# A change to a kernel

A Trainium2 kernel in raw Bass. Each change is traced through the code before it is run; then its result is given, and at the end why.

## The inputs

From the reference program:

~~~python
kernel_name = 'mk_gnn_ffn_d2_gnn_r8_1fa3ff'
~~~

The reference program's inputs, by name, type and shape:

~~~text
x: float32 [3750, 512]
src: int32 [60000]
dst: int32 [60000]
edge_type_8: int32 [60000]
edge_weight: float32 [60000]
L0_gnn_Wfc: float32 [8, 64, 512]
L0_gnn_Wa: float32 [8, 128]
L0_gnn_w1: float32 [256, 512]
L0_gnn_b1: float32 [256]
L0_gnn_w2: float32 [512, 256]
L0_gnn_b2: float32 [512]
L0_gnn_ln_g: float32 [512]
L0_gnn_ln_b: float32 [512]
L0_ffn_gate_weight: float32 [512, 16]
L0_ffn_w1: float32 [16, 512, 512]
L0_ffn_b1: float32 [16, 512]
L0_ffn_w2: float32 [16, 512, 512]
L0_ffn_b2: float32 [16, 512]
L1_gnn_W: float32 [512, 512]
L1_gnn_a_src: float32 [8, 64]
L1_gnn_a_dst: float32 [8, 64]
L1_gnn_et_emb: float32 [8, 8]
L1_gnn_ln_gamma: float32 [512]
L1_gnn_ln_beta: float32 [512]
L1_ffn_Wr: float32 [8, 512]
L1_ffn_br: float32 [8]
L1_ffn_W1: float32 [8, 512, 256]
L1_ffn_b1: float32 [8, 256]
L1_ffn_W2: float32 [8, 256, 512]
L1_ffn_b2: float32 [8, 512]
~~~

## The kernel

This version passes the check below. Parts that the changes do not touch are left out, as marked.

~~~python
from contextlib import ExitStack
import concourse.bass as bass
from concourse import mybir
F32 = mybir.dt.float32
BF16 = mybir.dt.bfloat16
I32 = mybir.dt.int32
ALU = mybir.AluOpType
ACT = mybir.ActivationFunctionType
AX = mybir.AxisListType.X
P = 128
N = 3750
D = 512
KC = D // P
NT = -(-N // P)
NPAD = NT * P
H, DH = 8, 64
E = 60000
CH = 16
GE = 256
J = GE // P
GC = 15
CL = GC * GE
EPAD = CH * CL
NG = EPAD // GE
NGR = -(-E // GE)
# ... lines 26 to 39 stand in the diff
OPEN = 4
SCALE_BLOCK = 16
SCALE_RING = 64
SLOTS = 8
LOOK = NT - SLOTS
RING = LOOK + 5
HD = D // 2
GP = NG // 2
WORD = 256
PAD_DST = NPAD - 1
EPS = 1e-5
BIG = 1.0e30
TB = 3
NB = NT // TB
BT = TB * P
DFF0 = 256
E0 = 16
CAP = N // E0 * 2
Q0 = 4
PQ = CAP // Q0
E1, DFF1 = 8, 256
F1 = DFF1 // P
# ... lines 62 to 68 stand in the diff
        self.eng, self.sem, self.base, self.k, self.i, self.per = eng, sem, 0, 0, None, 0
    def enter(self, i, per):
        self.base, self.k, self.i, self.per = self.base + self.k, 0, i, per
    def leave(self, rounds):
        assert self.k == self.per, (self.k, self.per)
        self.base, self.k, self.i = self.base + rounds * self.per, 0, None
    def __call__(self, ins):
        self.k += 1
        ins.then_inc(self.sem, 1)
        if self.i is None:
            self.eng.wait_ge(self.sem, self.base + self.k)
        else:
            self.eng.wait_ge(self.sem, self.i * self.per + (self.base + self.k))
def wait_here(eng, sem, value, passed):
    eng.wait_ge(sem, value)
    eng.sem_inc(passed, 1)
# ... lines 85 to 88 left out
def setup(k):
    nc = k.nc
    with ExitStack() as ctx:
        sem = lambda n: nc.alloc_semaphore(name="setup_" + n)
        sb = lambda n, s, d: ctx.enter_context(nc.sbuf_tensor("setup_" + n, s, d))
        consts_ready, chain_sem, pool_chain = sem("consts_ready"), sem("chain"), sem("pool_chain")
        gate_i = sb("gate_i", [P, 1], I32)
# ... lines 96 to 98 left out
        spread_at = sb("spread_at", [P, HT * H + P], F32)
        shifts = sb("shifts", [P, 30], I32)
        one_i = sb("one_i", [P, 30], I32)
        with nc.Block() as block:
            @block.gpsimd
            def _(pool):
# ... lines 105 to 107 left out
                g.iota(gate_i[:, :], pattern=[[0, 1]], base=0, channel_multiplier=1)
# ... lines 109 to 111 left out
                iota(spread_at[:, :], [[1, HT * H + P]], base=-HT * H)
                g.memset(one_i[:, :], 1)
                chain(g.iota(shifts[:, :], pattern=[[-1, 30]], base=29, channel_multiplier=0))
                pool.sem_inc(consts_ready, 1)
                g.memset(k.ones[:, :], 1.0)
                chain(g.memset(k.ident[:, :], 0.0))
                g.affine_select(out=k.ident[:, :], in_=k.ident[:, :], compare_op=ALU.not_equal, fill=1.0, base=0,
                                pattern=[[-1, P]], channel_multiplier=1)
                chain(g.memset(k.before[:, :], 1.0))
                g.affine_select(out=k.before[:, :], in_=k.before[:, :], compare_op=ALU.is_gt, fill=0.0, base=0,
                                pattern=[[1, P]], channel_multiplier=-1)
            @block.vector
            def _(dve):
                v = nc.vector
                chain = Chain(dve, chain_sem)
                v.memset(k.eps[:, :], EPS)
                v.memset(k.tiny[:, :], 1e-10)
                v.memset(k.zero_bf[:, :], 0.0)
                dve.wait_ge(consts_ready, 1)
# ... lines 131 to 137 stand in the diff
                v.tensor_scalar(k.valid[:, :], k.node[:, :], float(N), None, ALU.is_lt)
                chain(v.tensor_copy(pmod[:, :], pmod_i[:, :]))
                v.tensor_scalar(k.spread[:, :], spread_at[:, :], pmod[:, 0:1], None, ALU.is_equal)
                v.tensor_copy(k.kind[:, :], pmod[:, 0:1])
                v.tensor_copy(k.half_tile[:, 0:1], pmod[:, 1:2])
                v.tensor_scalar(k.half_tile[:, 1:2], pmod[:, 1:2], float(HT), None, ALU.add)
                v.tensor_scalar(k.head_sel[:, :], k.iota[:, 0:H], pmod[:, 0:1], None, ALU.is_equal)
                v.tensor_scalar(k.head_sel_t[:, :], q7[0:H, :], k.pid[0:H, 0:1], None, ALU.is_equal)
                v.tensor_scalar(k.chunk_sel[:, 1:CH + 1], k.iota[:, 0:CH], pmod[:, 1:2], None, ALU.is_equal)
def normalise(k, out, t):
    return k.nc.vector.tensor_scalar(out, k.x[:, t, :], k.mv[:, t, 0:1], k.rstd[:, bass.ds(t, 1)], ALU.subtract, ALU.mult)
def front(k, name, layer, I, w_dram, a_src_dram, a_dst_dram):
    nc = k.nc
    slope = 0.01 if layer == 0 else 0.2
    with ExitStack() as ctx:
        sem = lambda n: nc.alloc_semaphore(name=name + n)
        sb = lambda n, s, d: ctx.enter_context(nc.sbuf_tensor(name + n, s, d))
        e = sb("e", [P, CL], F32)
        d = sb("d", [P, CL], F32)
        edge = sb("edge", [P, 3, CL], F32)
        spread_out = k.alpha
        wide = sb("wide", [P, CL + 2], F32)
        TO = 16
        NOH = NG * J // TO
        bf_view = lambda at, n: e[:, at:at + n // 2].bitcast(BF16)
        oh_lo = bf_view(0, 2 * TO * P).rearrange("p (u t n) -> p u t n", u=2, t=TO)
        oh_hi = bf_view(TO * P, 2 * TO * NT).rearrange("p (u t n) -> p u t n", u=2, t=TO)
        dst_i, src_i = (e[:, TO * (P + NT) + n * NG * J:TO * (P + NT) + (n + 1) * NG * J].bitcast(I32) for n in range(2))
        part_i = d[:, 0:2 * NG * J].bitcast(I32).rearrange("p (a n) -> p a n", a=2)
        split = d[:, 2 * NG * J:3 * NG * J].bitcast(BF16).rearrange("p (a n) -> p a n", a=2)
        upper = d[:, 3 * NG * J:4 * NG * J]
        lo_hi = upper.bitcast(BF16).rearrange("p (a n) -> p a n", a=2)
        hist, first, dump, empty = (d[:, 4 * NG * J + n * NT:4 * NG * J + (n + 1) * NT] for n in range(4))
# ... lines 171 to 177 stand in the diff
        hn, a_b = (early[:, n * 2 * 2 * D:(n + 1) * 2 * 2 * D].bitcast(F32).rearrange("p (a d) -> p a d", a=2) for n in range(2))
        late_rows = edge[:, 2, 0:S].bitcast(BF16)
        row_slots = [a.rearrange("p (r n) -> p r n", r=2) for a in (early[:, :], late_rows)]
        onehot = w[:, :, :].rearrange("p c n -> p (c n)").bitcast(BF16).rearrange("p (u a n) -> p u a n", u=OH, a=2)
        masked = z
        hn_t = lambda c, at: (k.alpha[:, at] if c == KC - 1 else edge[:, c, at])
        bounds = edge[:, 0:2, :].rearrange("p a n -> p (a n)").bitcast(BF16).rearrange("p (a n) -> p a n", a=4)
        PREV, NEXT, TO_FIRST, TO_LAST = range(4)
        bn = sb("bn", [P, 2, SBT, 6], F32)
        table = sb("table", [P, 3, NT, H], BF16)
        s_src, s_dst_nodes = sb("s_src", [P, NT, H], F32), sb("s_dst", [P, NT, H], F32)
        room = d[:, KC * D:]
        rest = room[:, 0:NT * H].rearrange("p (t h) -> p t h", h=H)
        by_kind = room[:, NT * H:NT * H + P].rearrange("p (c h) -> p c h", h=H)
        et = room[:, NT * H + P:NT * H + P + H]
# ... lines 193 to 200 stand in the diff
        carry_sum = sb("carry_sum", [H, CH + 2], F32)
        flags = wide[:, 0:CL].bitcast(BF16).rearrange("p (a n) -> p a n", a=2)
        group_of = w[:, 0:2, 0:STEPS]
        if layer == 0:
            dst_rows = k.columns[0:GP, :, :].rearrange("p n j -> p (n j)")[:, 0:2 * GE].rearrange("p (a n) -> p a n", a=2)
        rows = sb("rows", [H, CH], F32)
        back = sb("back", [P, CH], F32)
        init = sb("init", [P, 1], F32)
        loaded, chain_sem, scan_chain = sem("loaded"), sem("chain"), sem("scan_chain")
        x_padded, x_loaded = sem("x_padded"), [sem(f"x_loaded{b}") for b in range(NT // SBT)]
        lists_loaded, dst_loaded, parts_ready, parts_stored = sem("lists_loaded"), sem("dst_loaded"), sem("parts_ready"), sem("parts_stored")
        filled, table_filled, onehots_made, onehots_used, hist_ready, ranks_ready, first_ready = (
            sem("filled"), sem("table_filled"), sem("onehots_made"), sem("onehots_used"), sem("hist_ready"), sem("ranks_ready"), sem("first_ready"))
        var_ready, std_ready, hn_ready, hn_turned, hn_t_ready = (
            sem("var_ready"), sem("std_ready"), sem("hn_ready"), sem("hn_turned"), sem("hn_t_ready"))
        wa_ready, scored, s_copied, s_stored, scattered, table_ready = (
            sem("wa_ready"), sem("scored"), sem("s_copied"), sem("s_stored"), sem("scattered"), sem("table_ready"))
        z_ready, z_copied, z_stored = sem("z_ready"), sem("z_copied"), [sem(f"z_stored{u}") for u in range(2)]
        gathered = [sem(f"gathered{n}") for n in range(GS * J)]
        turned, turn_copied = sem("turned"), sem("turn_copied")
        d_loaded = [sem(f"d_loaded{r}") for r in range(DR)]
        keys_loaded, tiles_loaded = ([sem(f"{n}_loaded{u}") for u in range(2)] for n in ("keys", "tiles"))
        onehot_ready, selected, mask_done, block_done = sem("onehot_ready"), sem("selected"), sem("mask_done"), sem("block_done")
        wide_loaded, bounds_ready, bounds_stored, bounds_loaded = (
            sem("wide_loaded"), sem("bounds_ready"), sem("bounds_stored"), sem("bounds_loaded"))
        kinds_loaded, kinds_ready, kinds_spread, mod_read = sem("kinds_loaded"), sem("kinds_ready"), sem("kinds_spread"), sem("mod_read")
        to_pe, from_pe, to_act, from_act = sem("to_pe"), sem("from_pe"), sem("to_act"), sem("from_act")
        back_pe, back_out, back_act = sem("back_pe"), sem("back_out"), sem("back_act")
        rows_loaded, columns_ready, columns_made, wide_read, flags_ready, logs_in, logs_out = (
            sem(n) for n in ("rows_loaded", "columns_ready", "columns_made", "wide_read", "flags_ready", "logs_in", "logs_out"))
# ... lines 231 to 239 stand in the diff
        MP = -(-CL // 512)
        piece = lambda m: slice(m * 512, min(CL, (m + 1) * 512))
        turns_at = TURNS_AT[layer]
        turn_order = [turns_at[m] for m in sorted(turns_at)]
        with nc.Block() as block:
            @block.sync
            def _(sp):
                def load_x(b):
                    rows = I["x"] if layer == 0 else k.x_rows
                    last = NT // SBT - 1
                    full = SBT - 1 if layer == 0 and b == last else SBT
                    sp.dma_start(k.x[:, b * SBT:b * SBT + full, :],
                                 rows[b * SBT * P:(b * SBT + full) * P, :].rearrange("(t p) d -> p t d", p=P)).then_inc(x_loaded[b], 16)
                    if layer == 0 and b == last:
                        sp.wait_ge(x_padded, 1)
                        sp.dma_start(k.x[0:N - (NT - 1) * P, NT - 1, :], rows[(NT - 1) * P:N, :]).then_inc(x_loaded[b], 16)
                load_x(0)
# ... lines 257 to 261 left out
                if layer == 0:
# ... lines 263 to 265 left out
                    sp.dma_start(k.src_chunks[:, :], I["src_chunks"][:, G0 * J * CH:]).then_inc(lists_loaded, 16)
                    sp.dma_start(dst_rows.bitcast(I32), I["dst_list"][1:1 + EPAD].rearrange("(a g n) -> g a n", a=2, n=GE)).then_inc(rows_loaded, 16)
# ... lines 268 to 271 left out
                for c in range(CH):
                    rows = slice(c * H, (c + 1) * H)
# ... lines 274 to 282 left out
                keys, tiles = (a.rearrange("(c f) -> c f", c=CH)[:, 0:S] for a in (k.src_key, k.src_tile))
                def load_rows(c):
                    if c >= 2:
                        sp.wait_ge(onehot_ready, (c - 1) * TBLK)
                    sp.dma_start(row_slots[c % 2][:, 0, :], keys[c].partition_broadcast(P)).then_inc(keys_loaded[c % 2], 16)
                    if c >= 2:
                        sp.wait_ge(mask_done, (c - 1) * TBLK)
                    sp.dma_start(row_slots[c % 2][:, 1, :], tiles[c].partition_broadcast(P)).then_inc(tiles_loaded[c % 2], 16)
# ... lines 291 to 297 left out
                    if layer == 0 and n == 10:
                        sp.wait_ge(parts_stored, 32)
                        load_rows(0)
                    sp.wait_ge(z_copied, n + 1)
                    sp.dma_start(k.z_rows.rearrange("(t p) d -> t p d", p=P)[n], z[:, n % 2, :]).then_inc(z_stored[n % 2], 16)
                sp.wait_ge(z_ready, NT)
                load_rows(1)
                load_rows(2)
                load_rows(3)
                if layer == 1:
                    sp.dma_start(bounds, k.run_bounds.rearrange("a p n -> p a n")).then_inc(bounds_loaded, 16)
                for c in range(4, CH):
                    load_rows(c)
                if layer == 0:
                    sp.wait_ge(bounds_ready, 4)
                    sp.dma_start(k.run_bounds.rearrange("a p n -> p a n"), bounds).then_inc(bounds_stored, 16)
            @block.gpsimd
            def _(pool):
                def pick(i):
                    for j in range(J):
                        for c in range(CH):
                            n = (i * J + j) * CH + c
                            at = (i * J + j) * P + c * H
                            pool.indirect_dma_start(picked[:, at:at + H], None, k.src_scores[:, :],
                                                    bass.IndirectOffsetOnAxis(k.src_chunks[:, n:n + 1], 0)).then_inc(gathered[i * J + j], 16)
                if layer == 0:
                    nc.gpsimd.memset(k.x[:, NT - 1, :], 0.0).then_inc(x_padded, 1)
                    nc.gpsimd.memset(z[:, :, :], -BIG).then_inc(filled, 1)
                    pool.wait_ge(lists_loaded, 32)
                if layer == 0:
                    pool.wait_ge(s_stored, 16)
                else:
                    pool.wait_ge(s_copied, 2)
                for i in range(PICKS_BEFORE[layer]):
                    pick(i)
                if layer == 0:
                    pool.wait_ge(first_ready, 1)
                    pool.wait_ge(table_filled, 16)
                for n in range(NT):
                    pool.indirect_dma_start(k.first_scores[:, :], bass.IndirectOffsetOnAxis(k.first_edge[:, n:n + 1], 0),
                                            s_dst_nodes[:, n, :], None).then_inc(scattered, 16)
                if layer == 1:
                    pool.wait_ge(s_stored, 16)
                for i in range(PICKS_BEFORE[layer], GS):
                    pick(i)
            @block.vector
            def _(dve):
# ... lines 345 to 383 left out
                for part in range(3):
                    ins = v.tensor_copy(table[:, part], left)
                    if part < 2:
                        chain(ins)
                        chain(v.tensor_tensor(rest[:, :, :], left, table[:, part], ALU.subtract))
# ... lines 389 to 391 left out
                def make_bounds(step):
                    if step == 0:
                        dve.wait_ge(wide_loaded, 16 * CH)
                        chain(v.tensor_tensor(bounds[:, PREV, :], dst[:, 0:CL], dst[:, 1:CL + 1], ALU.is_equal))
                    elif step == 1:
                        chain(v.tensor_tensor(bounds[:, NEXT, :], dst[:, 2:CL + 2], dst[:, 1:CL + 1], ALU.is_equal))
# ... lines 398 to 408 left out
                if layer == 0:
                    dve.wait_ge(dst_loaded, 32)
                    v.tensor_single_scalar(part_i[:, 0, :], src_i, P - 1, ALU.bitwise_and)
                    v.tensor_scalar(upper, src_i, float(HT * P), None, ALU.is_ge)
                    chain(v.tensor_single_scalar(part_i[:, 1, :], src_i, 7, ALU.logical_shift_right))
                    v.scalar_tensor_tensor(split[:, 0, :], upper, float(P), part_i[:, 0, :], ALU.mult, ALU.add)
                    chain(v.scalar_tensor_tensor(split[:, 1, :], upper, -float(HT), part_i[:, 1, :], ALU.mult, ALU.add))
# ... lines 416 to 419 left out
                    lanes = k.ps[7][:, 0:P]
                    chain(v.tensor_copy(lanes, k.iota))
                    for b in range(NOH):
                        if b >= 2:
                            dve.wait_ge(onehots_used, b - 1)
                        at = slice(b * TO, b * TO + TO)
                        v.tensor_tensor(oh_lo[:, b % 2], bcast_last(lo_hi[:, 0, at], P), lanes.unsqueeze(1).to_broadcast([P, TO, P]), ALU.is_equal)
                        v.tensor_tensor(oh_hi[:, b % 2], bcast_last(lo_hi[:, 1, at], NT), lanes[:, 0:NT].unsqueeze(1).to_broadcast([P, TO, NT]),
                                        ALU.is_equal).then_inc(onehots_made, 1)
# ... lines 429 to 431 left out
                    v.tensor_scalar(empty, hist, 0.0, None, ALU.is_equal)
# ... lines 433 to 443 left out
                else:
                    dve.wait_ge(kinds_loaded, 16 * CH + 16)
                    v.tensor_tensor(by_kind[:, :, :], et[:, :].unsqueeze(1).to_broadcast([P, CH, H]), bcast_last(k.chunk_sel[:, 1:CH + 1], H), ALU.mult)
                    chain(v.tensor_scalar(e[:, :], e[:, :].bitcast(I32), k.kind[:, 0:1], None, ALU.is_equal))
# ... lines 448 to 456 left out
                if layer == 0:
                    v.memset(ck, 0.0)
                    v.tensor_scalar(freed, k.steps[:, :], 1.0, None, ALU.add)
                    chain(v.tensor_scalar(g256, k.steps[:, :], float(GE), float(GE), ALU.mult, ALU.add))
                for m in range(PICKS + 1):
                    if layer == 0 and 4 <= m < 4 + NT - 1:
                        count_ends(m - 4)
                    if layer == 0 and m == 4 + NT:
                        chain(v.tensor_copy(kg[0:1, 0:NT - 1], kt[0:1, 0:NT - 1]))
                        chain(v.tensor_tensor(kt[:, 0:NT - 1], kt[:, 0:NT - 1], k.tile_iota[:, 0:NT - 1], ALU.add))
                    if layer == 0 and 5 + NT <= m < 5 + NT + NT - 1:
                        count_steps(m - 5 - NT)
                    if layer == 0 and m >= 3 and m % 10 == 3:
                        make_bounds(m // 10)
                    if m < PICKS:
                        c, b = m // TBLK, m % TBLK
                        if b == 0:
                            dve.wait_ge(keys_loaded[c % 2], c // 2 * 16 + 16)
# ... lines 475 to 481 stand in the diff
                        if b == 0:
                            dve.wait_ge(tiles_loaded[c % 2], c // 2 * 16 + 16)
# ... lines 484 to 491 stand in the diff
                    v.tensor_scalar(base_row[0:1, :], ck[0:1, :], -float(P), None, ALU.mult)
                    v.tensor_scalar(k.tile_end[:, :], kt[0:1, 0:NT - 1], 1.0, None, ALU.add)
                    v.tensor_copy(k.group_freed[:, :], freed[0:1, 0:NGR])
                    chain(v.tensor_tensor(steps_f, k.steps[:, :], ck, ALU.subtract))
                    for a in range(2):
                        ins = v.tensor_scalar(group_of[0:GP, a, :], steps_f[0:GP, :], -float(a * GP), k.pid[0:GP, 0:1], ALU.add, ALU.is_equal)
                    ins.then_inc(columns_ready, 1)
                    chain(v.scalar_tensor_tensor(cmp[0:1, :], ck[0:1, :], float(WORD), steps_f[0:1, :], ALU.mult, ALU.add))
                    v.tensor_scalar(k.step_word[:, :], cmp[0:1, :], float(WORD + 1), None, ALU.add)
            @block.tensor
            def _(pe):
                def turn(n):
                    pe.wait_ge(hn_ready, n + 1)
                    if n >= 2:
                        pe.wait_ge(hn_t_ready, n - 1)
# ... lines 507 to 509 left out
                def score(g):
# ... lines 511 to 514 left out
                    for c in range(KC):
                        mm = nc.tensor.matmul(k.ps[2 + g % 2][0:2 * H, 0:len(tiles) * P], wa[:, c, :], hn_t(c, slice(tiles[0] * P, (tiles[-1] + 1) * P)),
                                              start=(c == 0), stop=(c == KC - 1))
                    mm.then_inc(scored, 1)
                def turn_scores(g):
                    pe.wait_ge(s_taken, g + 1)
                    for j, n in enumerate(group_tiles(g)):
                        mm = nc.tensor.transpose(k.ps[5][:, n * 2 * H:(n + 1) * 2 * H], s_t[:, g % 2, j * P:(j + 1) * P], k.ident[0:2 * H, 0:2 * H])
# ... lines 523 to 540 left out
                for n in range(NT):
                    if n + LEAD < NT:
                        turn(n + LEAD)
                    if n % SG == SG - 1 or n == NT - 1:
                        score(n // SG)
                        if n >= SG:
                            turn_scores(n // SG - 1)
                turn_scores(NSG - 1)
                for n in range(NT):
                    if n >= 2:
                        pe.wait_ge(z_copied, n - 1)
                    for c in range(KC):
                        mm = nc.tensor.matmul(k.ps[3 + n % 2][:, :], hn_t(c, slice(n * P, (n + 1) * P)), w[:, c, :], start=(c == 0), stop=(c == KC - 1))
# ... lines 554 to 569 left out
                parts = table[:, :, :, :].rearrange("p s (a t) h -> p s a (t h)", a=2)
                def turn_block(m):
                    kind, n = turn_order[m]
                    if kind == "g":
                        for j in range(J):
                            pe.wait_ge(gathered[n * J + j], 16 * CH)
                    else:
                        pe.wait_ge(d_loaded[n % DR], (n // DR + 1) * 32)
                    if m >= 1:
                        pe.wait_ge(turn_copied, m)
                    for j in range(J):
                        block_in = picked[:, picked_at(n, j)] if kind == "g" else g_d[:, n % DR, j, :]
                        mm = nc.tensor.transpose(k.ps[0][:, j * P:(j + 1) * P], block_in, k.ident[:, :])
                    mm.then_inc(turned, 1)
                for m in range(PICKS + 1):
                    if m < PICKS:
# ... lines 586 to 594 stand in the diff
                        turn_block(turn_order.index(turns_at[m]))
                    if m >= 1:
# ... lines 597 to 603 stand in the diff
                    for j in range(J):
                        out = k.ps[5 + j][:, 0:STEPS]
                        for a in range(2):
                            nc.tensor.matmul(out, dst_rows[:, a, j * P:(j + 1) * P], group_of[0:GP, a, :], start=(a == 0), stop=False)
                        mm = nc.tensor.matmul(out, k.ones[0:1, :], base_row[0:1, :], start=False, stop=True)
                    mm.then_inc(columns_made, 1)
            @block.scalar
            def _(act):
                first = k.first_scores[0:EPAD].rearrange("(c g j p) h -> g j p c h", c=CH, g=GC, j=J)
                def root(b):
                    act.wait_ge(var_ready, b + 1)
                    nc.scalar.activation(std[:, b * SBT:(b + 1) * SBT], k.mv[:, b * SBT:(b + 1) * SBT, 1], ACT.Sqrt, bias=k.eps[:, 0:1]).then_inc(std_ready, 1)
                def load_dst(n):
                    for j in range(J):
                        act.dma_start(g_d[:, n % DR, j, :].rearrange("p (c h) -> p c h", c=CH), first[n, j]).then_inc(d_loaded[n % DR], 16)
                def take_scores(g):
# ... lines 620 to 625 left out
                    nc.scalar.copy(s_t[:, g % 2, 0:w_], k.ps[2 + g % 2][0:2 * H, 0:w_]).then_inc(s_taken, 1)
                root(0)
                root(1)
                for n in range(NT):
                    at = slice(n * P, (n + 1) * P)
# ... lines 631 to 634 left out
                    nc.scalar.copy(edge[:, :, at], turned_x[:, 0:KC - 1, :])
                    nc.scalar.copy(k.alpha[:, at], turned_x[:, KC - 1, :]).then_inc(hn_t_ready, 1)
                    if n >= LEAD and (n - LEAD) % SG == SG - 1:
                        take_scores((n - LEAD) // SG)
                for g in range((NT - LEAD) // SG, NSG):
                    take_scores(g)
                for n in range(NT):
# ... lines 642 to 646 left out
                    nc.scalar.copy(z[:, n % 2, :], k.ps[3 + n % 2][:, :]).then_inc(z_copied, 1)
                act.wait_ge(z_ready, NT)
                if layer == 0:
                    act.wait_ge(first_ready, 1)
                else:
                    act.wait_ge(mod_read, MP)
                for m, (kind, n) in enumerate(turn_order):
                    if (kind, n) == ("d", 0):
                        act.wait_ge(scattered, 16 * NT)
                        for r in range(DR):
                            load_dst(r)
                    act.wait_ge(turned, m + 1)
                    out = d[:, block_cols(n)] if kind == "d" else e[:, block_cols(G0 + n)]
                    nc.scalar.copy(out, k.ps[0][:, 0:GE]).then_inc(turn_copied, 1)
                    if kind == "d" and n + DR < GC:
# ... lines 662 to 668 stand in the diff
        av = k.alpha[:, :].rearrange("p (c g j h) -> p c g j h", c=CH, g=GC, j=J)
        TURNS = GC * J
        TG = 4
        TGS = -(-TURNS // TG)
        TR = 4
        turns_of = lambda u: range(u * TG, min(TURNS, (u + 1) * TG))
        backwards_of, values_of = (False, False, True, False, True), (0, 0, 1, 2, 1)
        ag = av.rearrange("p c g j h -> p (g j) c h")
        def take_back(copy, u):
            own = turns_of(u)
            return copy(ag[:, own.start:own.stop, :, :], k.ps[2 + u % TR][:, 0:len(own) * P].rearrange("p (n c h) -> p n c h", c=CH, h=H))
        with nc.Block() as block:
            @block.sync
            def _(sp):
                sp.wait_ge(bounds_stored if layer == 0 else bounds_loaded, 16)
            @block.vector
            def _(dve):
# ... lines 686 to 745 left out
                for n in range(PIECES):
                    at = slice(n * PW, (n + 1) * PW)
# ... lines 748 to 755 left out
                for n in range(PIECES):
                    at = slice(n * PW, (n + 1) * PW)
                    v.scalar_tensor_tensor(total[:, at], far[:, at], init[:, 0:1], total[:, at], ALU.add, ALU.max).then_inc(logs_in, 1)
                for n in range(PIECES):
                    at = slice(n * PW, (n + 1) * PW)
# ... lines 761 to 767 left out
            def _(act):
# ... lines 769 to 773 left out
                for a, kind in enumerate((PREV, TO_FIRST)):
                    ins = nc.scalar.activation(flags[:, a, :], bounds[:, kind, :], ACT.Relu, bias=k.ones[:, 0:1])
                ins.then_inc(flags_ready, 1)
                for n in range(PIECES):
                    at = slice(n * PW, (n + 1) * PW)
                    act.wait_ge(to_act, n + 1)
                    nc.scalar.activation(spread_out[:, at], e[:, at], ACT.Exp).then_inc(from_act, 1)
                for n in range(PIECES):
                    at = slice(n * PW, (n + 1) * PW)
                    act.wait_ge(logs_in, n + 1)
                    shift = dict(bias=k.tiny[:, 0:1]) if layer == 1 else {}
                    nc.scalar.activation(spread_out[:, at], spread_out[:, at], ACT.Ln, **shift).then_inc(logs_out, 1)
                for n in range(PIECES):
                    at = slice(n * PW, (n + 1) * PW)
                    act.wait_ge(to_act, PIECES + n + 1)
                    nc.scalar.activation(e[:, at], e[:, at], ACT.Exp).then_inc(from_act, 1)
                for u in range(1, TGS, 2):
                    act.wait_ge(back_pe, turns_of(u)[-1] + 1)
                    take_back(nc.scalar.copy, u).then_inc(back_act, 1)
# ... lines 793 to 808 left out
def aggregate(k, name, layer):
    nc = k.nc
    with ExitStack() as ctx:
        sem = lambda n: nc.alloc_semaphore(name=name + n)
        sb = lambda n, s, d: ctx.enter_context(nc.sbuf_tensor(name + n, s, d))
        zg = sb("zg", [P, SLOTS, J, D], F32)
        onehot = sb("onehot", [P, RING, J, P], F32)
# ... lines 816 to 822 left out
        lanes = k.banks[:, OPEN + 1, 0:P]
        scales = k.banks[:, 6:8, :].rearrange("p b n -> p (b n)")
        slot = lambda g: (g + 1) % SLOTS
        with nc.Block() as block:
            @block.scalar
            def _(act):
                chain = Chain(act, act_chain)
                bank = lambda t: k.banks[:, (t + 1) % OPEN, :]
                def begin(t):
                    if layer == 0:
                        nc.scalar.copy(bank(t), k.zero_bf[:, 0:1].to_broadcast([P, D])).then_inc(zeroed, 1)
# ... lines 834 to 845 left out
                for t in range(NT):
# ... lines 847 to 850 left out
                    sums = dict(accum_out=total[:, t:t + 1]) if layer == 1 else {}
                    nc.scalar.activation(k.acc_all[:, t, :], bank(t), ACT.Copy, **sums).then_inc(evicted, 1)
# ... lines 853 to 857 left out
                if layer == 1:
                    nc.scalar.activation(squares, squares, ACT.Sqrt, bias=k.eps[:, 0:1], scale=1.0 / D).then_inc(std_ready, 1)
# ... lines 860 to 875 left out
            def _(dve):
# ... lines 877 to 881 left out
                def make_onehot(n):
                    if n >= RING:
                        dve.wait_ge(summed, n - RING + 1)
                    v.tensor_tensor(onehot[:, n % RING, :, :], lanes.unsqueeze(1).to_broadcast([P, J, P]), bcast_last(k.columns[:, n, :], P),
                                    ALU.is_equal).then_inc(onehot_ready, 1)
                if layer == 1:
                    v.scalar_tensor_tensor(shift, k.mv[:, :, 0], -1.0, k.rstd[:, :], ALU.mult, ALU.mult).then_inc(shift_ready, 1)
                v.tensor_copy(lanes, k.iota).then_inc(lanes_copied, 1)
# ... lines 890 to 914 left out
            def _(pe):
# ... lines 916 to 926 left out
                for n in range(STEPS):
# ... lines 928 to 930 left out
                    for j in range(J):
                        mm = nc.tensor.matmul(k.banks[:, bass.ds(bank, 1), :].rearrange("p a n -> p (a n)"), onehot[:, n % RING, j, :],
# ... lines 933 to 945 left out
        ins = v.bn_stats(stat[:, j, :], src[:, j, :])
    chain(ins)
    for j in range(TB):
        ins = v.bn_aggr(mv[:, j, :], stat[:, j, :])
# ... lines 950 to 953 left out
        ins = v.scalar_tensor_tensor(res[:, j, :], res[:, j, :], mv[:, j, 0:1], gain, ALU.subtract, ALU.mult)
# ... lines 955 to 959 left out
        ins = v.scalar_tensor_tensor(xt, res[:, j, :], std[:, j:j + 1], xt, ALU.mult, ALU.add)
# ... lines 961 to 963 left out
def renew(k, dve, chain, n, std2, std2_ready, shift, x_ready):
    v = k.nc.vector
    b = slice(n * TB, (n + 1) * TB)
# ... lines 967 to 969 left out
def root(k, act, out, var, var_ready, ready, n):
    act.wait_ge(var_ready, n + 1)
    k.nc.scalar.activation(out, var, ACT.Sqrt, bias=k.eps[:, 0:1]).then_inc(ready, 1)
# ... lines 973 to 976 left out
        ins = k.nc.scalar.activation(xn[:, j, :], k.x[:, t, :], ACT.Identity, bias=shift[:, t:t + 1], scale=k.rstd[:, t:t + 1])
    ins.then_inc(xn_ready, 1)
def finish_layer0(k, I):
    nc = k.nc
    name = "fin0_"
    with ExitStack() as ctx:
        sem = lambda n: nc.alloc_semaphore(name=name + n)
        sb = lambda n, s, d: ctx.enter_context(nc.sbuf_tensor(name + n, s, d))
# ... lines 985 to 1009 left out
        with nc.Block() as block:
            @block.sync
            def _(sp):
# ... lines 1013 to 1016 left out
                for n, a in enumerate(("L0_gnn_b2", "L0_gnn_ln_g", "L0_gnn_ln_b")):
# ... lines 1018 to 1063 left out
            def _(act):
# ... lines 1065 to 1073 left out
                def take(turned, n, out, at):
                    for j in range(TB):
                        act.wait_ge(turned, n * TB + (j + 1))
                        nc.scalar.copy(out[:, :, j * P:(j + 1) * P], k.ps[(at + j) % 2][:, :].rearrange("p (c n) -> p c n", c=KC)).then_inc(turn_copied, 1)
# ... lines 1078 to 1123 left out
            def _(pe):
                def turn(ready, turned, n, src, at):
                    pe.wait_ge(ready, n + 1)
                    for j in range(TB):
# ... lines 1128 to 1131 left out
                        mm.then_inc(turned, 1)
# ... lines 1133 to 1178 left out
def finish_layer1(k, I):
    nc = k.nc
    name = "fin1_"
    with ExitStack() as ctx:
        sem = lambda n: nc.alloc_semaphore(name=name + n)
        sb = lambda n, s, d: ctx.enter_context(nc.sbuf_tensor(name + n, s, d))
# ... lines 1185 to 1198 left out
        with nc.Block() as block:
            @block.sync
            def _(sp):
                for n, a in enumerate(("L1_gnn_ln_gamma", "L1_gnn_ln_beta")):
# ... lines 1203 to 1232 left out
            def _(act):
# ... lines 1234 to 1238 left out
                def take(n):
                    if n > 0:
                        act.wait_ge(scored, n)
                    for j in range(TB):
                        act.wait_ge(x_turned, n * TB + (j + 1))
                        nc.scalar.copy(x_t[:, :, j * P:(j + 1) * P], k.ps[j][:, :].rearrange("p (c n) -> p c n", c=KC)).then_inc(turn_copied, 1)
# ... lines 1245 to 1278 left out
def choose_tokens(k, I):
    nc = k.nc
    name = "choose_"
    with ExitStack() as ctx:
        sem = lambda n: nc.alloc_semaphore(name=name + n)
        sb = lambda n, s, d: ctx.enter_context(nc.sbuf_tensor(name + n, s, d))
# ... lines 1285 to 1306 left out
        with nc.Block() as block:
# ... lines 1308 to 1316 left out
            def _(dve):
# ... lines 1318 to 1355 left out
                chain(v.tensor_tensor(sel[:, 1, :, :], aff[:, :, :], level, ALU.is_equal))
# ... lines 1357 to 1375 left out
                v.tensor_copy(vals[:, :, :, 0], k.pid[:, 0:1].unsqueeze(2).to_broadcast([P, E0, NT]))
                v.tensor_copy(vals[:, :, :, 1], k.tile_iota[:, :].unsqueeze(1).to_broadcast([P, E0, NT]))
                for part in range(3):
                    chain(v.tensor_copy(vals[:, :, :, 2 + part], aff[:, :, :]))
                    chain(v.tensor_tensor(aff[:, :, :], aff[:, :, :], vals[:, :, :, 2 + part], ALU.subtract))
# ... lines 1381 to 1384 left out
                v.tensor_tensor(in_quarter[:, :, :, :].rearrange("p e t q -> p (e t) q"), bcast_last(flat(tmp_q), Q0),
                                k.iota[:, 0:Q0].unsqueeze(1).to_broadcast([P, W, Q0]), ALU.is_equal)
# ... lines 1387 to 1405 left out
def experts0(k, I):
# ... lines 1407 to 1410 left out
    with ExitStack() as ctx:
        sem = lambda n: nc.alloc_semaphore(name=name + n)
        sb = lambda n, s, d: ctx.enter_context(nc.sbuf_tensor(name + n, s, d))
# ... lines 1414 to 1423 left out
        part = sb("part", [PQ, 2, Q0], F32)
        chain_sem, turned, xg_t_ready, h_ready, h_done, y_ready, y_done = (
            sem(n) for n in ("chain", "turned", "xg_t_ready", "h_ready", "h_done", "y_ready", "y_done"))
# ... lines 1427 to 1432 left out
        assert F == Q0 and U == 2 and LISTING * U + AHEAD0 == E0 - 1
# ... lines 1434 to 1437 left out
        with nc.Block() as block:
# ... lines 1439 to 1472 left out
            def _(dve):
                v = nc.vector
                chain = Chain(dve, chain_sem)
                def place_list(n, b):
                    at = k.place[:, :, :].rearrange("p e t -> p (e t)")[:, bass.ds(n * NT, NT)]
                    v.tensor_tensor(placed[:, b], bcast_last(at, PQ), k.iota_bf[:, 0:PQ].unsqueeze(1).to_broadcast([P, NT, PQ]),
                                    ALU.is_equal).then_inc(placed_ready, 1)
                def read_list(n, b):
                    dve.wait_ge(list_copied, n + 1)
                    at = bass.ds(n * Q0, Q0)
                    v.tensor_tensor(part[:, 1, :], listed[:, b, :, 4], listed[:, b, :, 3], ALU.add)
                    chain(v.scalar_tensor_tensor(part[:, 0, :], listed[:, b, :, 1], float(P), listed[:, b, :, 0], ALU.mult, ALU.add))
                    v.tensor_tensor(gates[:, at], part[:, 1, :], listed[:, b, :, 2], ALU.add)
                    chain(v.tensor_copy(tokens[:, at], part[:, 0, :]))
# ... lines 1487 to 1521 left out
            def _(act):
                def take(n):
                    for q in range(Q0):
                        act.wait_ge(turned, n * Q0 + (q + 1))
                        nc.scalar.copy(xg_t[:, :, q * PQ:(q + 1) * PQ],
                                       k.ps[q][:, 0:KC * PQ].rearrange("p (c n) -> p c n", c=KC)).then_inc(xg_t_ready, 1)
                def take_list(n, bank, b):
                    act.wait_ge(list_summed, n + 1)
                    nc.scalar.copy(listed[:, b, :, :].rearrange("p q f -> p (q f)"), k.ps[bank][0:PQ, 0:Q0 * 5]).then_inc(list_copied, 1)
# ... lines 1531 to 1548 left out
            def _(pe):
                def turn(n, u, i, h_count):
                    pe.wait_ge(gathered[u], i * (16 * Q0) + 16 * Q0)
                    for q in range(Q0):
# ... lines 1553 to 1558 left out
                        mm.then_inc(turned, 1)
# ... lines 1560 to 1598 left out
        sb = lambda n, s, d: ctx.enter_context(nc.sbuf_tensor("exp0_" + n, s, d))
# ... lines 1600 to 1605 left out
def route1(k, I):
    nc = k.nc
    name = "route1_"
    with ExitStack() as ctx:
        sem = lambda n: nc.alloc_semaphore(name=name + n)
        sb = lambda n, s, d: ctx.enter_context(nc.sbuf_tensor(name + n, s, d))
# ... lines 1612 to 1644 left out
        with nc.Block() as block:
# ... lines 1646 to 1659 left out
            def _(dve):
# ... lines 1661 to 1686 left out
                for s in range(2):
                    ins = v.tensor_tensor(oh[:, s, :, :], expert, bcast_last(top_f[:, s, :], E1), ALU.is_equal)
# ... lines 1689 to 1720 left out
                chain(v.tensor_tensor(high, bcast_last(slot_bf[:, 1, :], MT), k.iota_bf[:, 0:MT].unsqueeze(1).to_broadcast([P, W2, MT]), ALU.is_equal))
                chain(v.tensor_scalar(named[:, :, 0, :], high, k.pid[:, 0:1], None, ALU.mult))
# ... lines 1723 to 1726 left out
                for b in range(PIECES):
                    at = slice(b * WB, (b + 1) * WB)
                    if b >= LOWS:
                        dve.wait_ge(low_taken, b - LOWS + 1)
                    v.tensor_tensor(low[:, b % LOWS, :, :], bcast_last(slot_bf[:, 0, at], P), k.iota_bf[:, :].unsqueeze(1).to_broadcast([P, WB, P]),
                                    ALU.is_equal).then_inc(low_ready, 1)
# ... lines 1733 to 1757 left out
def experts1(k, I):
    nc = k.nc
    name = "exp1_"
    with ExitStack() as ctx:
        sem = lambda n: nc.alloc_semaphore(name=name + n)
        sb = lambda n, s, d: ctx.enter_context(nc.sbuf_tensor(name + n, s, d))
# ... lines 1764 to 1769 left out
        turned, x_t_ready, g_ready, h_ready, gelu_done, h_turned, h_t_ready, y_ready, y_done, y_free, y_stored, passed = (
            sem(n) for n in ("turned", "x_t_ready", "g_ready", "h_ready", "gelu_done", "h_turned", "h_t_ready",
# ... lines 1772 to 1774 left out
        with nc.Block() as block:
# ... lines 1776 to 1786 left out
            def _(pool):
                for n in range(MT):
                    if n >= TB:
                        pool.wait_ge(turned, n + 1)
# ... lines 1791 to 1793 left out
            def _(dve):
                v = nc.vector
                def take(i):
                    for j in range(TB):
                        dve.wait_ge(turned, i * TB + (j + 1 + TB))
# ... lines 1799 to 1828 left out
            def _(pe):
                def turn(i):
                    for j in range(TB):
# ... lines 1832 to 1835 left out
                        mm.then_inc(turned, 1)
# ... lines 1837 to 1861 left out
                pe.sem_inc(turned, TB)
# ... lines 1863 to 1870 left out
        sb = lambda n, s: ctx.enter_context(nc.sbuf_tensor("exp1_" + n, s, F32))
# ... lines 1872 to 1875 left out
def combine1(k, out):
    nc = k.nc
    name = "combine_"
    with ExitStack() as ctx:
        sem = lambda n: nc.alloc_semaphore(name=name + n)
        sb = lambda n, s, d: ctx.enter_context(nc.sbuf_tensor(name + n, s, d))
# ... lines 1882 to 1922 left out
def build(nc, I, out):
    k = Core()
    k.nc = nc
    with ExitStack() as ctx:
        sb = lambda n, s, d: ctx.enter_context(nc.sbuf_tensor(n, s, d))
        k.banks = ctx.enter_context(nc.psum_tensor("bank", [P, 8, 512], F32))
        k.ps = [k.banks[:, b, :] for b in range(8)]
        dram = lambda n, s, d=F32: nc.dram_tensor(n, s, d, kind="Internal").ap()
        k.src_key = dram("src_key", (EPAD,), BF16)
        k.src_tile = dram("src_tile", (EPAD,), BF16)
        k.run_bounds = dram("run_bounds", (4, P, CL), BF16)
        k.z_rows = dram("z_rows", (NPAD, D))
        k.src_scores = dram("src_scores", (NPAD, H))
        k.first_scores = dram("first_scores", (EPAD + NPAD, H))
        k.x_rows = dram("x_rows", (NPAD, D))
        k.hn_rows = dram("hn_rows", (NPAD, D))
        k.slot_out = dram("slot_out", ((MT + 2) * P, D))
        k.x = sb("x", [P, NT, D], F32)
        k.ident = sb("ident", [P, P], F32)
        k.ones = sb("ones", [P, P], F32)
        k.before = sb("before", [P, P], F32)
        k.steps = sb("steps", [P, STEPS], F32)
        k.iota = k.steps[:, 0:P]
        k.iota_bf = sb("iota_bf", [P, P], BF16)
# ... lines 1947 to 1969 stand in the diff
        k.rstd = sb("rstd", [P, NT], F32)
        k.weights = sb("weights", [P, NT, 2], F32)
        k.token_slots = sb("token_slots", [P, NT + CB, 2], I32)
        k.slot_tokens = sb("slot_tokens", [P, MT], I32)
        k.tile_expert = sb("tile_expert", [1, MT], I32)
        k.slot_token = k.slot_tokens[0:PQ, 0:E0 * Q0].rearrange("p (e q) -> p e q", e=E0)
        k.slot_gate = sb("slot_gate", [PQ, E0, Q0], F32)
        def stage(run, *args):
            with nc.cleanup_on_exit():
                run(k, *args)
        stage(setup)
        for layer in range(2):
            w, a_src, a_dst = (("L0_gnn_WfcT", "L0_gnn_a_src", "L0_gnn_a_dst"), ("L1_gnn_WT", "L1_gnn_a_src", "L1_gnn_a_dst"))[layer]
            with ExitStack() as gnn:
                k.alpha = gnn.enter_context(nc.sbuf_tensor(f"alpha{layer}", [P, NG * J * H], F32))
# ... lines 1985 to 1996 left out
def kernel(**inputs):
# ... lines 1998 to 2004 left out
    by_group = lambda v: v.reshape(CH, GC, J, P).transpose(3, 0, 1, 2).reshape(P, -1)
    by_chunk = lambda v: v.reshape(CH, GC, J, P).transpose(3, 1, 2, 0).reshape(P, -1)
# ... lines 2007 to 2027 left out
    I = {n: nc.dram_tensor("in_" + n, v.shape, mb.dt.from_np(v.dtype), kind="ExternalInput").ap() for n, v in arrays.items()}
    out = nc.dram_tensor("out_x", (N, D), F32, kind="ExternalOutput").ap()
# ... lines 2030 to 2032 left out
~~~

## The check

Each version is built for the chip and then run in the instruction-level simulator with its race detector on. The run must end, and the outputs must be finite and agree with the reference within bounds. A version can fail by a data race, a semaphore race, a deadlock, NaN or inf, wrong values, a read of memory that it has not written, or a refusal by the build. The simulator fills memory that was never written with NaN and refuses most reads of bytes that still belong to an earlier tile.

## Change 1, to the kernel above

~~~diff
--- before.py
+++ after.py
@@ -26,14 +26,15 @@
 SB = 2 * GE
 TBLK = 5
 HD = D // 2
-GS = GC - 2 * TBLK
+GS = GC - 2 * TBLK + 1
+PB = GC - GS
 SBT = 6
 LEAD = 4
 DR = 5
 PICKS = CH * TBLK
 PICKS_BEFORE = (3, 0)
-TURNS_AT = ({**{28 + 3 * n: ("d", n) for n in range(GC - 1)}, 72: ("d", GC - 1), **{m: ("g", i) for i, m in enumerate((4, 9, 14, 45, 65))}},
-            {**{4 + 4 * n: ("d", n) for n in range(GC - 1)}, 78: ("d", GC - 1), **{m: ("g", i) for i, m in enumerate((2, 7, 21, 37, 53))}})
+TURNS_AT = ({**{28 + 3 * n: ("d", n) for n in range(GC - 1)}, 72: ("d", GC - 1), **{m: ("g", i) for i, m in enumerate((4, 9, 14, 45, 60, 70))}},
+            {**{4 + 4 * n: ("d", n) for n in range(GC - 1)}, 78: ("d", GC - 1), **{m: ("g", i) for i, m in enumerate((2, 7, 21, 37, 53, 74))}})
 OH = 4
 HT = NT // 2
 STEPS = NGR + NT - 1
@@ -62,7 +63,7 @@
 MT = (2 * N + E1 * (P - 1)) // P
 CB = 6
 NEVER = 9999.0
-assert TBLK * 2 + GS == GC and all(len(a) == GC + GS for a in TURNS_AT) and HT * H <= P and HT * 2 == NT
+assert PB == 2 * TBLK - 1 and all(len(a) == GC + GS for a in TURNS_AT) and HT * H <= P and HT * 2 == NT
 assert NT % TB == 0 and MT % TB == 0 and NT % CB == 0 and NGR < WORD and GP <= P and J == 2 and PQ * Q0 == CAP and NG >= NGR and P * CH * GC * J == EPAD
 class Chain:
     def __init__(self, eng, sem):
@@ -131,7 +132,6 @@
                 v.tensor_single_scalar(pmod_i[:, 0:1], gate_i[:, :], H - 1, ALU.bitwise_and)
                 chain(v.tensor_single_scalar(pmod_i[:, 1:2], gate_i[:, :], 3, ALU.logical_shift_right))
                 v.tensor_copy(k.iota_bf[:, :], k.iota)
-                v.tensor_copy(k.pid[:, :], gate_i[:, :])
                 v.tensor_copy(k.lanes[:, 0:1], gate_i[:, :])
                 v.tensor_scalar(k.lanes[:, 1:2], k.node[:, 0:1], float(P), None, ALU.add)
                 v.tensor_tensor(k.bits[:, :], one_i[:, :], shifts[:, :], ALU.logical_shift_left)
@@ -171,7 +171,9 @@
         ck, cmp, freed, steps_f = (k.alpha[:, n * STEPS:(n + 1) * STEPS] for n in range(4))
         base_row = k.alpha[:, 4 * STEPS:5 * STEPS]
         kt, kg, g256 = k.alpha[:, 6 * STEPS:6 * STEPS + NT], k.alpha[:, 6 * STEPS + NT:6 * STEPS + 2 * NT], k.alpha[:, 7 * STEPS:8 * STEPS]
-        S = TBLK * SB
+        S = PB * GE
+        pick_cols = lambda b: slice(b * SB, min(S, (b + 1) * SB))
+        pick_width = lambda b: pick_cols(b).stop - b * SB
         early = sb("early", [P, 2 * S], BF16)
         w = sb("w", [P, KC, D], F32)
         z = sb("z", [P, 2, D], F32)
@@ -193,8 +195,8 @@
         spare = room[:, NT * H + P + H:]
         wa = spare[:, 0:KC * 2 * H].rearrange("p (c n) -> p c n", c=KC)
         incl, std = (spare[:, KC * 2 * H + n * NT:KC * 2 * H + (n + 1) * NT] for n in range(2))
-        picked = d[:, TBLK * SB:]
-        g_d = edge[:, 2, S:].rearrange("p (r j n) -> p r j n", r=DR, j=J)
+        picked = d[:, PB * GE:]
+        g_d = edge[:, 2, S:S + DR * GE].rearrange("p (r j n) -> p r j n", r=DR, j=J)
         cc = sb("cc", [P, 3, 2, CH], F32)
         pen = sb("pen", [P, 3], F32)
         carry = sb("carry", [H, CH + 2], F32)
@@ -231,9 +233,9 @@
         SG = 4
         NSG = -(-NT // SG)
         group_tiles = lambda g: range(g * SG, min(NT, (g + 1) * SG))
-        s_t = d[0:2 * H, TBLK * SB:TBLK * SB + 2 * SG * P].rearrange("s (u n) -> s u n", u=2)
+        s_t = d[0:2 * H, PB * GE:PB * GE + 2 * SG * P].rearrange("s (u n) -> s u n", u=2)
         s_taken, s_turned = sem("s_taken"), sem("s_turned")
-        G0 = 2 * TBLK
+        G0 = PB
         block_cols = lambda g: slice(g * GE, (g + 1) * GE)
         picked_at = lambda i, j: slice((i * J + j) * P, (i * J + j + 1) * P)
         sums = [k.ps[n] for n in (7, 2, 3, 4, 1)]
@@ -475,7 +477,7 @@
                         if m >= OH:
                             dve.wait_ge(selected, m - OH + 1)
                         for half in range(2):
-                            ins = v.tensor_scalar(onehot[:, m % OH, half, :], row_slots[c % 2][:, 0, b * SB:(b + 1) * SB], k.lanes[:, half:half + 1], None, ALU.is_equal)
+                            ins = v.tensor_scalar(onehot[:, m % OH, half, 0:pick_width(b)], row_slots[c % 2][:, 0, pick_cols(b)], k.lanes[:, half:half + 1], None, ALU.is_equal)
                         ins.then_inc(onehot_ready, 1)
                     if m >= 1:
                         c, b, u = (m - 1) // TBLK, (m - 1) % TBLK, (m - 1) % 2
@@ -484,8 +486,9 @@
                         if m >= 3:
                             dve.wait_ge(block_done, m - 2)
                         dve.wait_ge(selected, m)
-                        v.scalar_tensor_tensor(masked[0:HT * H, u, :], row_slots[c % 2][0:HT * H, 1, b * SB:(b + 1) * SB], k.half_tile[0:HT * H, 0:1],
-                                               k.ps[5 + u][0:HT * H, :], ALU.is_equal, ALU.mult).then_inc(mask_done, 1)
+                        wide_b = pick_width(b)
+                        v.scalar_tensor_tensor(masked[0:HT * H, u, 0:wide_b], row_slots[c % 2][0:HT * H, 1, pick_cols(b)], k.half_tile[0:HT * H, 0:1],
+                                               k.ps[5 + u][0:HT * H, 0:wide_b], ALU.is_equal, ALU.mult).then_inc(mask_done, 1)
                 if layer == 0:
                     dve.wait_ge(rows_loaded, 16)
                     v.tensor_copy(dst_rows, dst_rows.bitcast(I32))
@@ -586,9 +589,10 @@
                         pe.wait_ge(onehot_ready, m + 1)
                         if m >= 2:
                             pe.wait_ge(mask_done, m - 1)
+                        wide_b = pick_width(m % TBLK)
                         for part in range(3):
                             for half in range(2):
-                                mm = nc.tensor.matmul(k.ps[5 + m % 2][0:HT * H, :], parts[:, part, half, :], onehot[:, m % OH, half, :],
+                                mm = nc.tensor.matmul(k.ps[5 + m % 2][0:HT * H, 0:wide_b], parts[:, part, half, :], onehot[:, m % OH, half, 0:wide_b],
                                                       start=(part == 0 and half == 0), stop=(part == 2 and half == 1))
                         mm.then_inc(selected, 1)
                     if m in turns_at:
@@ -597,7 +601,7 @@
                         c, b = (m - 1) // TBLK, (m - 1) % TBLK
                         pe.wait_ge(mask_done, m)
                         at = HT * H - c * H
-                        nc.tensor.matmul(sums[b], k.spread[0:HT * H, at:at + P], masked[0:HT * H, (m - 1) % 2, :],
+                        nc.tensor.matmul(sums[b][:, 0:pick_width(b)], k.spread[0:HT * H, at:at + P], masked[0:HT * H, (m - 1) % 2, 0:pick_width(b)],
                                          start=(c == 0), stop=(c == CH - 1)).then_inc(block_done, 1)
                 if layer == 0:
                     pe.wait_ge(columns_ready, 1)
@@ -662,7 +666,7 @@
                         load_dst(n + DR)
                 for b in range(TBLK):
                     act.wait_ge(block_done, (CH - 1) * TBLK + b + 1)
-                    nc.scalar.copy(e[:, b * SB:(b + 1) * SB], sums[b])
+                    nc.scalar.copy(e[:, pick_cols(b)], sums[b][:, 0:pick_width(b)])
         PIECES = 5
         PW = CL // PIECES
         PT = PW // P
@@ -1947,23 +1951,21 @@
         k.tile_iota = k.steps[:, 0:NT]
         k.node = sb("node", [P, NT], F32)
         k.valid = sb("valid", [P, NT], F32)
-        k.pid = sb("pid", [P, 1], F32)
-        k.lanes = sb("lanes", [P, 2], F32)
-        k.eps = sb("eps", [P, 1], F32)
+        small = sb("small", [P, 7], F32)
+        k.lanes, k.half_tile = small[:, 0:2], small[:, 2:4]
+        k.pid = k.lanes[:, 0:1]
+        k.eps, k.tiny, k.kind = (small[:, n:n + 1] for n in (4, 5, 6))
         k.bits = sb("bits", [P, 30], I32)
         k.head_sel = sb("head_sel", [P, H], F32)
         k.head_sel_t = sb("head_sel_t", [H, P], F32)
         k.chunk_sel = sb("chunk_sel", [P, CH + 1], F32)
-        k.kind = sb("kind", [P, 1], F32)
         k.spread = sb("spread", [P, HT * H + P], F32)
-        k.half_tile = sb("half_tile", [P, 2], F32)
         k.first_edge = sb("first_edge", [P, NT], I32)
         k.step_word = sb("step_word", [1, STEPS], I32)
         k.tile_end = sb("tile_end", [1, NT - 1], I32)
         k.group_freed = sb("group_freed", [1, NGR], I32)
         k.zero_bf = sb("zero_bf", [P, P], BF16)
         k.columns = sb("columns", [P, STEPS, J], F32)
-        k.tiny = sb("tiny", [P, 1], F32)
         k.src_groups = sb("src_groups", [P, NG * J], I32)
         k.src_chunks = sb("src_chunks", [P, GS * J * CH], I32)
         k.mv = sb("mv", [P, NT, 2], F32)
~~~

### Trace

1. Hunks in order.
- Constants: GS 5→6, new PB=9, two TURNS_AT tables with one more "g" turn each; the assert follows.
- setup: the write of `k.pid` goes.
- front: S 2560→2304, new `pick_cols`/`pick_width`; `early`, `row_slots`, `late_rows` shrink.
- `picked` starts at d column 2304, `g_d` is bounded, `s_t` moves to d column 2304, G0 10→9.
- DVE compare/mask, PE select/sum and ACT copy-out use narrower widths (onehot, masked, banks 5/6, `sums`).
- build: pid, lanes, half_tile, eps, tiny, kind become slices of one `small` [P,7].

2. Constants. NT=30, CL=3840, NG=240. PB = 15-6 = 9 = 2*5-1, so the assert holds. The layer 0 table has 14+1+6=21 keys if none collide: the d keys are 28,31,...,67 and 72; 45, 60 and 70 are not among them. Layer 1: d keys 4,8,...,56 and 78; 2, 7, 21, 37, 53 and 74 are free. 21 = GC+GS, so no assert fires.

3. Widths. `pick_cols(0)` is 0:512, `pick_cols(3)` is 1536:2048, and `pick_cols(4)` is 2048:2304, width 256. Producer, matmul, mask and sum all use `pick_width` of the same block: the mask for m-1 takes b=(m-1)%TBLK, and PE selects with m%TBLK. The copy-out fills e[0:2304], and the g turns write `block_cols(9+n)`, 2304 to 3840. Full and disjoint.

4. Do the resized views fit? `early` has 4608 bf16; `hn, a_b` use 4096. `late_rows` is 2304 fp32, or 4608 bf16, split in two rows of 2304. `g_d` is columns 2304:3584 of edge row 2, 5*2*128=1280 columns. `src_chunks[:, G0*J*CH:]` is 480-288=192 columns, and the tile has GS*J*CH=192. All agree.

5. `k.pid` is now `k.lanes[:, 0:1]`. Is it written before use? `v.tensor_copy(k.lanes[:, 0:1], gate_i[:, :])` remains in the place beside the deleted copy, with the same value; the later `head_sel_t` read follows `chain(v.tensor_copy(pmod...))`. eps and tiny are memset through their slices, and kind and half_tile are written in setup as before. They are disjoint columns. Nothing wrong there.

6. Now d. `room = d[:, KC*D:]` starts at 4*512=2048. `rest` is 2048:2288, `by_kind` 2288:2416, `et` 2416:2424. `spare = room[:, NT*H+P+H:]` starts at 2424. `wa` is KC*2*H=64 columns, 2424:2488. `incl` is 2488:2518 and `std` 2518:2548. The old `picked` and `s_t` started at TBLK*SB=2560, just past all of these. The new start is 2304. So `picked` and `s_t` now cover part of by_kind and all of et, wa, incl and std.

7. Are the lifetimes disjoint? `s_t` is d[0:16, 2304:3328] as two halves of 512; half u=0 is 2304:2816 and contains wa on partitions 0 to 15. ACT writes it in `take_scores(g)` for even g: `nc.scalar.copy(s_t[:, g % 2, 0:w_], ...)`. PE reads `wa[:, c, :]` as the stationary operand in every `score(g)`, g=0..7, over all 128 partitions. So wa must live until score(7).

8. First trips. ACT runs take_scores(0) at n=7, since n-LEAD=3. PE runs score(1) at n=7 after turn(11), which has `pe.wait_ge(hn_t_ready, n - 1)`, that is 10. ACT reaches the tenth increment at n=9, behind take_scores(0) in its FIFO. Score(1) therefore reads wa with rows 0 to 15 replaced by raw scores: wrong scores for tiles 4 onward.

9. Middle trip. take_scores(2) falls at ACT n=15; score(3) at PE n=15 follows turn(19), waiting for 18. Again the write comes first, giving wrong data rather than an unordered pair.

10. Last trips. The ACT loop ends and `range((NT - LEAD) // SG, NSG)` gives take_scores(6) and (7). PE does score(6) at n=27 and score(7) at n=29; turn(n+LEAD) no longer runs from n=26. take_scores(6) must have score(6) finished, but does anything make it follow, or precede, score(7)? On PE, score(7) precedes turn_scores(6), whose `pe.wait_ge(s_taken, g + 1)` asks for 7 only after score(7) was issued; that orders neither. `hn_t_ready` at 30 is raised before take_scores(6), so a wait on it in score(7) does not put score(7) behind the copy. Thus ACT writes d[0:16, 2424:2488] while PE may load the same bytes as weights. The waits inside score and take_scores (lines 511 to 514, 620 to 625) are left out; a natural `scored` wait for group 6 counts 7, not 8. The Trainium skill's overview page says engines run in parallel and synchronise only through semaphores, so this pair is a data race.

11. Further overlaps. ACT's `root(b)` writes `std` and DVE is told by `std_ready`; take_scores(0) also overwrites 2518:2548 on 16 partitions with no visible wait on DVE's reading of later batches. In layer 0, pool waits `s_stored` and issues pick(0) by DMA to columns 2304:2560 on all partitions, before `pool.wait_ge(first_ready, 1)`; `incl` at 2488:2518 belongs to the ranks that lead to `first_ready`. That pick may land while incl is still live. Its accesses are in left-out lines, so this stays possible, not certain.

12. Other failures. The corrupted values are finite scores, so NaN is not expected first. Semaphore counts keep their totals: picks signal gathered[0..11], sized GS*J=12, each waited at 16*CH. No deadlock shows. Space shrinks.

13. Weighing. The region 2304:2560 is claimed twice while both users are live. Wrong scores follow on every schedule, but a race detector stops the run at an unordered pair (score(7) against take_scores(6), or std and incl) before outputs are compared. Forecast: a data race in front of layer 0, with wrong values as the alternative if the left-out waits order all the pairs.

Verdict before the run: it fails with a data race (chance of passing: 4 in 100).

### Result

The version failed with a data race.

~~~text
RaceCondition: Single-core race (core 0)
WRITE(front0_d) without proper synchronization with prior op WRITE(front0_d) which is Activation instruction #15, but this WRITE is only synchronized with Activation instructions through #14.
Prior Instruction I-3785 : ACT Activation wait:S[front0_var_ready]>=3 out=[dt.float32@front0_d_set+2530:[[3840, 128], [1, 6]]] in=[dt.float32@mv_set+25:[[60, 128], [2, 6]], dt.float32@small_set+4:[[7, 128], [1, 1]], 1, 0] func=ActivationFunctionType.Sqrt  update:S[front0_std_ready]++1
Current Instruction I-3794 : ACT TensorCopy wait:S[front0_wa_ready]>=1 out=[dt.float32@front0_d_set+2304:[[3840, 16], [1, 512]]] in=[dt.float32@bank_set+1024:[[4096, 16], [1, 512]]]  update:S[front0_s_taken]++1
~~~

## Trying a fix

Step 11 holds: `std` (columns 2518:2548) meets `s_t` from 2304; the message's I-3785 writes +2530, three-tile-batch `root(2)`, and I-3794 writes 2304:2816. Repair: `s_t` back at 2560, `spare` into the free last 256 columns, and layer 1 picks behind `mod_read`, because `by_kind` and `et` stay under `picked`.

~~~diff
--- before.py
+++ after.py
@@ -193,5 +193,5 @@
         by_kind = room[:, NT * H:NT * H + P].rearrange("p (c h) -> p c h", h=H)
         et = room[:, NT * H + P:NT * H + P + H]
-        spare = room[:, NT * H + P + H:]
+        spare = d[:, CL - GE:]
         wa = spare[:, 0:KC * 2 * H].rearrange("p (c n) -> p c n", c=KC)
         incl, std = (spare[:, KC * 2 * H + n * NT:KC * 2 * H + (n + 1) * NT] for n in range(2))
@@ -234,5 +234,5 @@
         NSG = -(-NT // SG)
         group_tiles = lambda g: range(g * SG, min(NT, (g + 1) * SG))
-        s_t = d[0:2 * H, PB * GE:PB * GE + 2 * SG * P].rearrange("s (u n) -> s u n", u=2)
+        s_t = d[0:2 * H, TBLK * SB:TBLK * SB + 2 * SG * P].rearrange("s (u n) -> s u n", u=2)
         s_taken, s_turned = sem("s_taken"), sem("s_turned")
         G0 = PB
@@ -340,4 +340,5 @@
                                             s_dst_nodes[:, n, :], None).then_inc(scattered, 16)
                 if layer == 1:
+                    pool.wait_ge(mod_read, MP)
                     pool.wait_ge(s_stored, 16)
                 for i in range(PICKS_BEFORE[layer], GS):
~~~

`s_t` ends at column 3584, and `wa`, `incl` and `std` take 124 columns from there. Only pick(5) lands on them, after `s_stored` and, in layer 0, `first_ready`. In layer 1, `mod_read` likely follows the last read of `by_kind` and cannot need a pick, as ACT waits for it before any turn. The risk is a left-out use of `spare` or `by_kind`, or a second fault behind this one. Chance of passing: 73 in 100.

The patched version failed with a data race.

~~~text
RaceCondition: Single-core race (core 0)
WRITE(front0_d) without proper synchronization with prior op READ(front0_d) which is DVE instruction #219, but this WRITE is only synchronized with DVE instructions through #203. The current op is SDMA packets on SWDGE queue 0 (qPoolDynamic) engines 0,1,2,3,4,5,6,7,8,9,10,11,12,13,14,15 (#198 on engine 0).
Prior Instruction I-1277 : DVE TensorScalarPtr out=[dt.float32@alpha0_set+264:[[3840, 128], [1, 234]], dt.float32@alpha0_set+1584:[[3840, 128], [1, 1]]] in=[dt.float32@alpha0_set+1848:[[3840, 128], [1, 234]], dt.float32@front0_d_set+3648:[[3840, 128], [1, 1]], 0] op0=AluOpType.is_lt reverse0=False op1=AluOpType.add reverse1=False apply_transpose=False is_tensor_scalar_addr=False is_scalar_tensor_tensor=False is_tensor_tensor_scan=False negate_second_output=False  update:S[front0_chain]++1
[cut]
~~~

### A second try, on top of the first

The first fault is gone; the patch fell short. The DVE instruction I-1277 reads `g256` (alpha +1848, 7 * 264) against `front0_d` +3648 and sums into `kt`. Column 3648 is 3584 + 64, the first of `incl`, so this is likely the body of `count_ends`, called for m = 4 to 32. `incl` therefore outlives `first_ready`. The current op is a Pool-queue DMA; its destination is cut, but only `pick(5)` of the printed picks writes there, and nothing makes it wait for the loop. The first patch's `spare` line moved `incl` under it. `incl` needs columns below 2304 that no turn overwrites before m = 33. The start of `room` serves: DVE finishes `rest` with the table, likely before it makes `incl`, and turn d8 comes at m = 52. `wa` and `std` can stay.

~~~diff
--- before.py
+++ after.py
@@ -195,5 +195,6 @@
         spare = d[:, CL - GE:]
         wa = spare[:, 0:KC * 2 * H].rearrange("p (c n) -> p c n", c=KC)
-        incl, std = (spare[:, KC * 2 * H + n * NT:KC * 2 * H + (n + 1) * NT] for n in range(2))
+        incl = room[:, 0:NT]
+        std = spare[:, KC * 2 * H:KC * 2 * H + NT]
         picked = d[:, PB * GE:]
         g_d = edge[:, 2, S:S + DR * GE].rearrange("p (r j n) -> p r j n", r=DR, j=J)
~~~

`incl` now lies at 2048:2078, outside every pick, `s_t` and `hist` to `empty`. ACT overwrites it with d8 only after PE has waited for `onehot_ready` of m = 52, which DVE raises after `count_ends`. The risk is that a left-out line writes `incl` before the last read of `rest`, or that `by_kind` in layer 1 is read beyond `mod_read`. Layer 1 has not yet been reached. Chance of passing: 77 in 100.

The patched version passed the check.

The pass confirms that `s_t` at 2560, with `wa` at 3584, `std` at 3648 and `incl` at 2048, leaves no reported race; it was not run on a chip. This cures the overlap. "three-tile-batch" is false: `SBT` is 6, and `root(2)` is the third batch. "Only pick(5) lands on them" leaves out the turn of block 14, in which ACT also writes columns 3584 to 3840, at m = 72 in layer 0 and m = 78 in layer 1. Placing `incl` over `rest` and waiting on `mod_read` relied on left-out lines. That wait was tested only with the rest, so the pass does not show that layer 1 needs it. The six picks and `PB` stay.

## Why change 1 failed

The rule, from the code and the messages, is that SBUF bytes which compute instructions have accessed may be taken for a new use only when nothing still needs their old contents and a wait or an explicit drain orders the new write behind those accesses. In the passing kernel the start at `TBLK * SB` kept `picked` and `s_t` above every view in `room`. From 2304, `take_scores(0)` writes over the `std` columns that `root(2)` wrote on the same engine, and no wait orders the two writes.

The second fault follows the same rule over a longer life. `first_ready` tells the Pool queue that the first edges are known; it does not say that DVE has finished with `incl`, which the pick loop likely still reads through `count_ends`. Before the change no pick could reach those bytes, so no wait was needed.

A chip would be harmed by the failing version too (not run): ACT is strict FIFO by the Trainium skill's PSUM page, and `score(1)` follows `take_scores(0)` through `hn_t_ready`, so it loads `wa` with 16 rows overwritten. Whether the reported ACT pair alone would misbehave is not settled.

The trace in hindsight. The forecast was right. Step 6 decided it, by laying the new start against `wa`, `incl` and `std`. Step 11 named the two writes of the first message, but looked for the missing wait on DVE's side. It also tied `incl` to the work before `first_ready`; the second message shows a later read in a patched layout, so its life is longer than that step took it to be. The pick over `incl` in the failing version, the `wa` overwrite of step 8 and the `score(7)` pair of step 10 were never reported by a run. In the patched version `s_t` starts at 2560 again, `picked` keeps 2304, and `wa`, `incl` and `std` lie elsewhere.

To carry over. When a change moves the start of a view carved from a shared SBUF buffer, lay out in columns every other view of that buffer, follow each to its last reader, and check that none is still live and that a wait or an explicit drain orders the new use behind its last access, including two writes by one engine. Do the same for every view that the repair moves.
